# A change to a kernel

A Trainium2 kernel in raw Bass. Each change is traced through the code before it is run; then its result is given, and at the end why.

## The inputs

The reference program's inputs, by name, type and shape:

~~~text
L0_attn_x: float32 [8, 1024, 256]
L0_attn_w_qkva: float32 [768, 256]
L0_attn_gamma: float32 [256]
L0_ffn_router_w: float32 [256, 8]
L0_ffn_w0_kernel: float32 [8, 256, 1368]
L0_ffn_w1_kernel: float32 [8, 256, 1368]
L0_ffn_wo_kernel: float32 [8, 1368, 256]
~~~

## The kernel

This version passes the check below. Parts that the changes do not touch are left out, as marked.

~~~python
from contextlib import ExitStack
import numpy as np
import concourse.bass as bass
from concourse import mybir
F32 = mybir.dt.float32
F32R = mybir.dt.float32r
BF16 = mybir.dt.bfloat16
I32 = mybir.dt.int32
ALU = mybir.AluOpType
ACT = mybir.ActivationFunctionType
AXX = mybir.AxisListType.X
P = 128
# ... lines 13 to 21 left out
        self.value = value
    def plus(self, n):
        return Turn(self.value + n)
    @property
    def parity(self):
        return self.value % 2
    def ring(self, n):
        return self.value % n
def wait(eng, sem, turn, per, more):
    if turn.value * per + more > 0:
        eng.wait_ge(sem, turn.value * per + more)
class Chain:
    def __init__(self, eng, sem, per):
        self.eng, self.sem, self.per = eng, sem, per
    def begin(self, turn, done=0):
        self.turn, self.n = turn, done
    def link(self, instruction):
        self.n += 1
        instruction.then_inc(self.sem, 1)
        wait(self.eng, self.sem, self.turn, self.per, self.n)
    def end(self):
        assert self.n == self.per, (self.n, self.per)
def lines(ap):
    return ap.rearrange("p (i q c) -> p q i c", q=4, c=4)
def build(nc, x_in, w_qkva, gamma_in, router_in, w0_in, w1_in, wo_in, out):
    G, S, D = x_in.shape
    E, _, H = w0_in.shape
    CAP = (2 * S // E + 3) // 4 * 4
    KD = D // P
    TILES = S // P
    HT = TILES // 2
# ... lines 53 to 59 stand in the diff
    PW = D // NB
    GT1, GT2, EX1, TOK, SRC = range(5)
    ESLOTS = G * CAP
    NSLOT = E * ESLOTS
    FT = ESLOTS // T
    FJ = T // P
    NTOK = G * S
    UCOL = 2 * KD * P
    WCOL = UCOL + D
    STAGES = 4
    XSLOTS = 3
    XG = TILES * D
# ... lines 72 to 77 stand in the diff
    with ExitStack() as ctx:
        def sb(name, shape, dt=F32):
            return ctx.enter_context(nc.sbuf_tensor(name, shape, dt))
        def sem(name):
            return ctx.enter_context(nc.semaphore(name))
        xring = sb("xring", [P, XSLOTS * XG])
        rows2 = sb("rows2", [P, 2, FJ, D])
        rows = sb("rows", [P, 2, TILES, D])
        sb("lead", [P, LEAD])
        xn = sb("xn", [P, HT, D])
        def ahead(name):
            sb(name + "_lead", [P, P - AHEAD - 4])
            tile = sb(name, [P, 2 * KD * T + 8], F32R)[:, 4:4 + 2 * KD * T]
            sb(name + "_tail", [P, AHEAD - 4])
            return tile.rearrange("p (b k t) -> p b k t", b=2, k=KD)
        xThi = ahead("xThi")
        xTlo = ahead("xTlo")
        wThi = sb("wThi", [P, KD, 3 * D], F32R)
        wTlo = sb("wTlo", [P, KD, 3 * D], F32R)
        sig = sb("sig", [P, KD, T])
        y = sb("y", [P, 2, KD, T])
        z = sb("z", [P, 2, KD, T])
        x2nT = sb("x2nT", [P, KD, T])
        whi = sb("whi", [P, HC, UCOL], F32R)
        wlo = sb("wlo", [P, HC, UCOL], F32R)
        wo = sb("wo", [P, HC, 2, D], F32R)
        stage = sb("stage", [P, STAGES, WCOL])
        hhi = sb("hhi", [P, 3, T], F32R)
        hlo = sb("hlo", [P, 3, T], F32R)
        ident = sb("ident", [P, P])
        before = sb("before", [P, P], BF16)
# ... lines 109 to 121 left out
        st2 = sb("st2", [P, 2, HT, 6])
        mv2 = sb("mv2", [P, 2, HT, 2])
        ve2 = sb("ve2", [P, 2, HT])
        sc2 = sb("sc2", [P, 2, HT])
        nb2 = sb("nb2", [P, 2, HT])
        mx = sb("mx", [P, TILES])
        dl = sb("dl", [P, TILES, E])
        ex = sb("ex", [P, TILES, E])
        sm = sb("sm", [P, TILES])
        rs = sb("rs", [P, TILES])
        raw = sb("raw", [P, TILES, E])
        eq = sb("eq", [P, TILES, E])
        gate = sb("gate", [P, 2, TILES])
        top = sb("top", [P, 2, TILES])
        mask = sb("mask", [P, 2, TILES + 1, E], BF16)
        cnt1 = sb("cnt1", [P, E])
        pos = sb("pos", [P, 2, TILES, E])
        psel = sb("psel", [P, 2, TILES])
        slotf = sb("slotf", [P, 2, TILES])
        sloti = sb("sloti", [P, RING, 2, TILES], I32)
        part = sb("part", [P, FJ, D])
        gsel = sb("gsel", [P, 2, FJ])
        gslot = sb("gslot", [P, 2, FJ])
        records = sb("records", [P, RING, TILES, REC])
        slot_records = sb("slot_records", [P, FT, FJ, REC])
        fill = sb("fill", [P, 2, FJ, REC])
        zero = sb("zero", [P, D // P])
        wraw = rows[:, 0].rearrange("p j c -> p (j c)")[:, 0:NCH * D].rearrange("p (c d) -> p c d", c=NCH)
# ... lines 150 to 155 stand in the diff
            return 16 * NB * NB * ((n - FT) // 2 + 1)
        bank = [ctx.enter_context(nc.psum_tensor(f"bank{i}", [P, 512], F32)) for i in range(8)]
        tA = bank[0:2]
        pa, pkv, pq = bank[2], bank[3], bank[4]
        tC = bank[5:7]
        lg = bank[7][:, 0:TILES * E]
        cum = bank[7][:, 128:128 + 2 * (TILES + 1) * E].rearrange("p (k t e) -> p k t e", k=2, e=E)
        tot = cum[:, 0, TILES, :]
        tr = bank[0]
        yb = [bank[4], bank[1], bank[5], bank[7]]
        def in_drain(e, t):
            return e == 0 and t < 2
        KEPT = range(5, HC)
        SPARE = {5: 0, 6: 1, 7: 2}
        assert (HC, KEPT[-1], UCOL) == (11, 10, T)
        def final(e, t):
            return e == E - 1 and t == FT - 1
        def h_high(e, t, hc):
            if final(e, t) and hc in SPARE:
                return whi[:, SPARE[hc], :]
            return hhi[:, hc % 3, :]
        def h_low(e, t, hc):
            if final(e, t) and hc in SPARE:
                return wlo[:, SPARE[hc], :]
            return hlo[:, hc % 3, :]
        WQ_ORDER = (1, 2, 0)
        def wq_raw(n):
            return (bank[5], bank[6], bank[4])[n][:, :].rearrange("p (k c) -> p k c", k=KD)
        def wq_part(w, n):
            return w[:, :, WQ_ORDER[n] * D:(WQ_ORDER[n] + 1) * D]
        def up_gate(e, t, hc):
            return bank[2] if (HC * t + hc) % 2 == 0 or in_drain(e, t) else bank[6]
        def up_value(e, t, hc):
            return bank[3]
# ... lines 190 to 220 left out
        split_hi = sem("split_hi")
        split_lo = sem("split_lo")
        a_done = sem("a_done")
        kv_done = sem("kv_done")
        q_done = sem("q_done")
        sig_done = sem("sig_done")
        scan_done = sem("scan_done")
        z_done = sem("z_done")
        back = sem("back")
        x1_done = sem("x1_done")
        stats2 = sem("stats2")
        pow2 = sem("pow2")
        fac2 = sem("fac2")
        norm2 = sem("norm2")
        x1_stored = [sem(f"x1_stored{h}") for h in range(2)]
        t2 = sem("t2")
        x2nT_done = sem("x2nT_done")
        logits = sem("logits")
        shifted = sem("shifted")
        exps = sem("exps")
        masks = sem("masks")
        counted = sem("counted")
        cum_read = sem("cum_read")
        routed = sem("routed")
        scattered = [[sem(f"scattered{h}{p}") for p in range(2)] for h in range(2)]
        w_staged = [sem(f"w_staged{i}") for i in range(STAGES)]
        w_hi0 = sem("w_hi0")
        w_split0 = sem("w_split0")
# ... lines 249 to 254 stand in the diff
        fx_hi = sem("fx_hi")
        fx_lo = sem("fx_lo")
        gate_done = sem("gate_done")
        part_done = sem("part_done")
        up0 = sem("up0")
        up1 = sem("up1")
        gelu_done = sem("gelu_done")
        mul_done = sem("mul_done")
        h_hi = sem("h_hi")
        h_lo = sem("h_lo")
        down = sem("down")
        y_read = sem("y_read")
        added = sem("added")
        rows_free = sem("rows_free")
        rows_done = sem("rows_done")
        final_rows = sem("final_rows")
        block = ctx.enter_context(nc.Block())
        def xslot(g, h, j, n=1):
            at = (g.value % XSLOTS) * XG + (h * HT + j) * D
            return xring[:, bass.ds(at, n * D)]
        def pipeline(stage_fn):
            for i in range(-2, G):
                stage_fn(Turn(i))
        before_last, last_group = Turn(G - 2), Turn(G - 1)
        SCATTERED = 16 * 2 * HT
        def wait_scattered(eng, g, h):
            if g.value >= RING:
                eng.wait_ge(scattered[h][g.parity], SCATTERED * ((g.value - RING) // 2 + 1))
        def live(i, ahead):
            return 0 <= i.value + ahead < G
        def experts(eng, fn):
# ... lines 286 to 307 stand in the diff
        def _(sync):
            def ring_half(g, h):
                at = (g.value % XSLOTS) * XG + h * HT * D
                return xring[:, bass.ds(at, HT * D)].rearrange("p (j c) -> p j c", j=HT)
            def load_x(g, h):
                if g.value >= XSLOTS:
                    wait(sync, x1_stored[h], g, 16, -16 * (XSLOTS - 1))
                    wait(sync, norm2, g, 2, -2 * XSLOTS + h + 1)
                wait(sync, x_loaded[h], g, 16, 0)
                sync.dma_start(
                    ring_half(g, h),
                    x_in[bass.ds(g.value, 1), h * T:(h + 1) * T, :].rearrange("o (j p) c -> p (o j) c", p=P),
                ).then_inc(x_loaded[h], 16)
            def store_x1(g, h):
                wait(sync, x1_done, g, 2, h + 1)
                wait(sync, x1_stored[h], g, 16, 0)
                sync.dma_start(
                    out[bass.ds(g.value, 1), h * T:(h + 1) * T, :].rearrange("o (j p) c -> p (o j) c", p=P),
                    ring_half(g, h),
                ).then_inc(x1_stored[h], 16)
            def first_weights(a, b):
                for hc in range(a, b):
                    sync.wait_ge(w_split0, chunk_before(hc) + 1)
                    weight_loads(sync, 0, hc)
            def store_x2(g, h):
                wait(sync, norm2, g, 2, h + 1)
                wait(sync, x2_stored[h], g, 16, 0)
                at = g.parity * S + h * T
                sync.dma_start(x2_rows[g.value // 2][at:at + T, :].rearrange("(j p) c -> p j c", p=P),
                               rows[:, g.parity, h * HT:(h + 1) * HT, :]).then_inc(x2_stored[h], 16)
            def empty_slots():
                tile_slots = slots[0:NSLOT, :].rearrange("(e t p j) c -> t p e (j c)", e=E, t=FT, j=FJ)
                for t in range(FT):
                    src = fill[:, t // 2, :, :].rearrange("p j c -> p (j c)")
                    sync.dma_start(tile_slots[t], src.unsqueeze(1).to_broadcast([P, E, FJ * REC])).then_inc(emptied, 16)
# ... lines 343 to 362 left out
            for hc in range(STAGES):
# ... lines 364 to 374 left out
            def load_records(e, t):
# ... lines 376 to 381 left out
                src = slots[0:NSLOT, :].rearrange("(e s) c -> e s c", e=E)[bass.ds(e, 1), t * T:(t + 1) * T, :]
                sync.dma_start(slot_records[:, t], src.rearrange("o (p j) c -> p (o j) c", p=P)).then_inc(
# ... lines 384 to 401 left out
            def expert(e, last):
                for t in range(FT):
                    if e > 0 and t == 0:
                        load_records(e, FT - 1)
                    elif t > 0 and not last:
                        load_records(e + 1, t - 1)
                    if t == FT - 1 and not last:
                        for hc in range(HC):
                            sync.wait_ge(w_split, HC * e + HC + chunk_before(hc) + 1)
                            weight_loads(sync, e + 1, hc)
                            if hc == STAGES:
                                move_pieces(FT * e + t + 2)
                    elif FT <= FT * e + t + 2 < FT * E:
# ... lines 415 to 418 left out
        def _(pool):
# ... lines 420 to 464 left out
            def scatter(a, b):
                for n in range(a, b):
# ... lines 467 to 469 left out
                    elif (n - a) % 2 == 0:
# ... lines 471 to 473 left out
                    for k in range(2):
                        pool.indirect_dma_start(
                            slots[:, :], bass.IndirectOffsetOnAxis(sloti[:, g.ring(RING), k, t:t + 1], 0),
                            records[:, g.ring(RING), t, :], None).then_inc(scattered[t // HT][g.parity], 16)
            def gather(e, t):
# ... lines 479 to 487 left out
                for j in range(FJ):
                    idx = slot_records[:, t, j, SRC:SRC + 1].bitcast(I32)
                    pool.indirect_dma_start(rows2[:, p, j, :], None, x2_rows[t][:, :],
                                            bass.IndirectOffsetOnAxis(idx, 0)).then_inc(rows_loaded[p], 16)
# ... lines 492 to 528 left out
            def adds(e, t):
                for j in range(FJ):
                    pool.wait_ge(y_read, FT * FJ * e + FJ * t + j + 1 + FJ)
                    idx = slot_records[:, t, j, TOK:TOK + 1].bitcast(I32)
                    pool.indirect_dma_start(out_rows, bass.IndirectOffsetOnAxis(idx, 0),
                                            ysb[:, t % 2, j, :], None, compute_op=ALU.add).then_inc(added, 16)
# ... lines 535 to 537 left out
            def expert(e, last):
                for t in range(FT):
# ... lines 540 to 543 left out
                    elif not last:
# ... lines 545 to 553 left out
        def _(act):
# ... lines 555 to 572 left out
            def split1(g, h):
# ... lines 574 to 576 left out
                for k in range(KD):
                    act.activation(xThi[:, h, k, :], tA[k][:, :], ACT.Copy, scale=gamma[:, k:k + 1]).then_inc(split_hi, 1)
# ... lines 579 to 586 left out
            def read_t2(g, h):
                wait(act, t2, g, 2, h + 1)
                wait(act, logits, g, 2, h)
                for k in range(KD):
                    act.activation(x2nT[:, k, :], tC[k][:, :], ACT.Copy).then_inc(x2nT_done, 1)
# ... lines 592 to 594 left out
            def projection_weights(n):
                act.wait_ge(wq_t, n + 1)
                act.activation(wq_part(wThi, n), wq_raw(n), ACT.Copy).then_inc(wq_hi, 1)
            def first_weights(hc):
                staged(act, 0, hc)
                act.activation(whi[:, hc, :], stage[:, hc % STAGES, 0:UCOL], ACT.Copy)
                act.activation(wo[:, hc, 0, :], stage[:, hc % STAGES, UCOL:WCOL], ACT.Copy).then_inc(w_hi0, 1)
            def prepare(e, t, k):
                if e == 0:
                    act.wait_ge(ft, KD * t + k + 1)
                    act.activation(xThi[:, t % 2, k, :], tr[:, :], ACT.Copy).then_inc(fx_hi, 1)
                else:
                    act.wait_ge(turned, KD * FT * (e - 1) + KD * t + k + 1)
                    act.activation(xThi[:, t % 2, k, :], rowsT[:, k, :], ACT.Copy).then_inc(fx_hi, 1)
# ... lines 609 to 645 left out
                    prepare(0, 0, 1)
                if C:
                    read_t2(i.plus(-1), 1)
                if A:
                    normalise1(i.plus(1), 1)
                for hc in first:
                    first_weights(hc)
            pipeline(step)
            act.wait_ge(scan_done, 4 * G)
            def drain(t, hc):
                if (t, hc) == (0, 1):
                    exponent(before_last)
                if (t, hc) == (0, 7):
                    normalise2(last_group, 0)
                if (t, hc) == (0, 8):
                    read_t2(last_group, 0)
                if (t, hc) == (0, 9):
                    normalise2(last_group, 1)
                if (t, hc) == (0, 10):
                    read_t2(last_group, 1)
                if (t, hc) == (1, 1):
                    exponent(last_group)
            def next_weights(e, hc):
                staged(act, e + 1, hc)
                act.wait_ge(down, HC * FT * e + HC * (FT - 1) + hc + 1 + FREE_DOWN)
                act.activation(whi[:, hc, :], stage[:, hc % STAGES, 0:UCOL], ACT.Copy)
                act.activation(wo[:, hc, 0, :], stage[:, hc % STAGES, UCOL:WCOL], ACT.Copy).then_inc(w_hi, 1)
            def expert(e, last):
# ... lines 674 to 684 stand in the diff
                            user = c - 6
                        if not (final(e, t) and hc in SPARE):
                            act.wait_ge(down, HC * FT * e + user + 1 + FREE_DOWN)
                        act.activation(h_high(e, t, hc)[0:n, :], hf[0:n, hc % 2, :], ACT.Copy).then_inc(h_hi, 1)
                        if hc in PREPARE and (t < FT - 1 or not last):
                            prepare(*(e, t + 1) if t < FT - 1 else (e + 1, 0), PREPARE.index(hc))
                        if e == 0:
                            drain(t, hc)
                        if fetch and hc >= 3:
                            next_weights(e, hc - 3)
                        if e > 0 and t == 0 and hc < 3:
                            next_weights(e - 1, HC - 3 + hc)
                    act.wait_ge(gate_done, FT * e + t + 1)
                    act.wait_ge(y_read, FJ * (FT * e + t + 1))
                    if final(e, t):
                        act.wait_ge(rows_free, FT * e + t + 1)
                    if (e, t) == (0, 0):
                        for h in range(2):
                            act.wait_ge(x1_stored[h], 16 * G)
                    for j in range(FJ):
                        if final(e, t):
                            act.wait_ge(final_rows, j + 1)
                        elif j == FJ - 1:
                            act.wait_ge(down, HC * FT * e + HC * (t + 1) + FREE_DOWN)
                        else:
                            filled = j // 2 * 2 + 2 if in_drain(e, t) else j + 1
                            act.wait_ge(rows_done, (FJ - 1) * (FT * e + t) + min(filled, FJ - 1))
                        if in_drain(e, t) or final(e, t):
                            if j == FJ // 2 and not final(e, t):
                                act.wait_ge(down, HC * FT * e + HC * (t + 1) + FREE_DOWN)
                            act.activation(ysb[:, t % 2, j, :], y_half(e, t, j), ACT.Copy,
                                           scale=gslot[:, t % 2, j:j + 1]).then_inc(y_read, 1)
                        else:
                            act.activation(part[:, j, :], yb[j][:, D:2 * D], ACT.Copy,
# ... lines 719 to 721 left out
        def _(dve):
            dve.sem_inc(w_split, HC)
            dve.sem_inc(mul_done, FREE_MUL)
# ... lines 725 to 742 left out
            def factors1(g):
                wait(dve, pow1, g, 1, 3)
                dve.scalar_tensor_tensor(out=nb1[:, g.parity], in0=mv1[:, :, :, 0], scalar=-1.0, in1=sc1[:, g.parity],
                                         op0=ALU.mult, op1=ALU.mult).then_inc(fac1, 1)
# ... lines 747 to 749 left out
            def factors_half(g, h):
                dve.wait_ge(pow1, 2 * g.value + h + 1)
                dve.scalar_tensor_tensor(out=nb1[:, g.parity, h, :], in0=mv1[:, h, :, 0], scalar=-1.0,
                                         in1=sc1[:, g.parity, h, :], op0=ALU.mult, op1=ALU.mult).then_inc(fac1, 1)
            def split1(g, h, k):
                wait(dve, split_hi, g, 4, 2 * h + k + 1)
                dve.scalar_tensor_tensor(out=xTlo[:, h, k, :], in0=tA[k][:, :], scalar=gamma[:, k:k + 1],
                                         in1=xThi[:, h, k, :].bitcast(F32), op0=ALU.mult,
                                         op1=ALU.subtract).then_inc(split_lo, 1)
            def scan(g, h, ch):
# ... lines 760 to 762 left out
                dve.tensor_tensor_scan(y[:, h, ch, :], sig[:, ch, :], pkv[:, :],
                                       0.0 if h == 0 else y[:, 0, ch, T - 1:T], ALU.mult, ALU.add).then_inc(scan_done, 1)
            def outputs(g, h, ch):
# ... lines 766 to 769 left out
                dve.tensor_tensor(z[:, h, ch, :], pq[:, :], y[:, h, ch, :], ALU.mult).then_inc(z_done, 1)
            def residual(g, h, m):
                wait(dve, back, g, 2, h + 1)
                at = xslot(g, h, 2 * m, 2)
                ins = dve.tensor_tensor(at, at, tC[m][:, :], ALU.add)
# ... lines 775 to 787 left out
            def variance2(g, h):
                wait(dve, stats_chain2, g, 4, 2 * h + 2)
                dve.tensor_scalar(ve2[:, h, :], mv2[:, h, :, 1], LN_EPS, None, ALU.add).then_inc(stats2, 1)
            def factors2(g, h):
                wait(dve, pow2, g, 2, h + 1)
                dve.scalar_tensor_tensor(out=nb2[:, h, :], in0=mv2[:, h, :, 0], scalar=-1.0, in1=sc2[:, h, :],
                                         op0=ALU.mult, op1=ALU.mult).then_inc(fac2, 1)
# ... lines 795 to 804 left out
            def choice(g, n):
# ... lines 806 to 808 left out
                elif n == 2:
# ... lines 810 to 814 left out
                elif n == 1:
                    dve.tensor_tensor(dl[:, :, :], lg3, over_experts(mx[:, :]), ALU.subtract).then_inc(shifted, 1)
                elif n == 2:
                    dve.reduce_sum(sm[:, :], ex[:, :, :], AXX).then_inc(choose_chain, 1)
                elif n == 3:
                    dve.reciprocal(rs[:, :], sm[:, :]).then_inc(choose_chain, 1)
                elif n == 4:
                    dve.tensor_tensor(raw[:, :, :], ex[:, :, :], over_experts(rs[:, :]), ALU.mult).then_inc(choose_chain, 1)
                elif n in (5, 11):
                    dve.reduce_max(gate[:, k, :], p[:, :, :], AXX).then_inc(choose_chain, 1)
                elif n in (6, 12):
                    dve.tensor_tensor(eq[:, :, :], p[:, :, :], over_experts(gate[:, k, :]),
                                      ALU.is_equal).then_inc(choose_chain, 1)
                elif n in (7, 13):
                    dve.tensor_tensor(dl[:, :, :], eq[:, :, :], ranks, ALU.mult).then_inc(choose_chain, 1)
                elif n in (8, 14):
                    dve.reduce_max(top[:, k, :], dl[:, :, :], AXX).then_inc(choose_chain, 1)
                elif n == 9:
                    dve.tensor_tensor(first_mask, dl[:, :, :], over_experts(top[:, 0, :]),
                                      ALU.is_equal).then_inc(choose_chain, 1)
                elif n == 10:
                    dve.scalar_tensor_tensor(out=flat(ex[:, :, :]), in0=flat(first_mask), scalar=0.0,
                                             in1=flat(raw[:, :, :]), op0=ALU.is_equal,
                                             op1=ALU.mult).then_inc(choose_chain, 1)
# ... lines 839 to 844 left out
            def placing(g, n):
# ... lines 846 to 850 left out
                elif n == 1:
                    dve.tensor_tensor(pos[:, 0, :, :], cum[:, 0, 0:TILES, :], first_mask, ALU.mult)
                elif n == 2:
                    wait(dve, place_chain, g, 7, 1)
                    dve.tensor_tensor(pos[:, 1, :, :], cum[:, 1, 0:TILES, :],
                                      cnt1[:, :].unsqueeze(1).to_broadcast([P, TILES, E]),
                                      ALU.add).then_inc(cum_read, 1)
                elif n == 3:
                    wait(dve, cum_read, g, 1, 1)
                    dve.tensor_tensor(pos[:, 1, :, :], pos[:, 1, :, :], second_mask, ALU.mult).then_inc(place_chain, 1)
                elif n == 4:
# ... lines 862 to 864 left out
                elif n == 5:
# ... lines 866 to 868 left out
                    dve.scalar_tensor_tensor(out=row_gates, in0=psel[:, :, :], scalar=float(CAP), in1=gate[:, :, :],
                                             op0=ALU.is_lt, op1=ALU.mult).then_inc(place_chain, 1)
                elif n == 6:
                    dve.scalar_tensor_tensor(out=slotf[:, :, :], in0=top[:, :, :], scalar=-float(ESLOTS),
                                             in1=psel[:, :, :], op0=ALU.mult, op1=ALU.add).then_inc(place_chain, 1)
                elif n == 7:
                    wait(dve, place_chain, g, 7, 5)
                    dve.scalar_tensor_tensor(out=slotf[:, :, :].rearrange("p k t -> p (k t)"),
                                             in0=slotf[:, :, :].rearrange("p k t -> p (k t)"),
                                             scalar=float(E * ESLOTS + g.value * CAP), in1=dump[:, g.parity],
                                             op0=ALU.add, op1=ALU.subtract).then_inc(place_chain, 1)
                elif n == 8:
                    wait(dve, place_chain, g, 7, 6)
                    dve.scalar_tensor_tensor(out=slotf[:, :, :], in0=row_gates, scalar=0.0, in1=slotf[:, :, :],
                                             op0=ALU.not_equal, op1=ALU.mult).then_inc(place_chain, 1)
                elif n == 9:
                    wait(dve, place_chain, g, 7, 7)
                    dve.tensor_tensor(sloti[:, g.ring(RING)].rearrange("p k t -> p (k t)"),
                                      slotf[:, :, :].rearrange("p k t -> p (k t)"), dump[:, g.parity], ALU.add)
                elif n == 10:
                    dve.tensor_scalar(row[:, :, EX1], top[:, 0, :], -1.0, float(E), ALU.mult, ALU.add)
                else:
                    dve.tensor_scalar(row[:, :, TOK].bitcast(I32), tokid[:, :], float(g.value * S), None,
                                      ALU.add).then_inc(routed, 1)
            def projection_weights(n):
                if n == 0:
                    dve.wait_ge(wq_t, 1)
                    dve.tensor_copy(wq_part(wThi, 0), wq_raw(0)).then_inc(wq_first, 1)
                    dve.wait_ge(wq_first, 1)
                else:
                    dve.wait_ge(wq_hi, n)
                dve.tensor_tensor(wq_part(wTlo, n), wq_raw(n), wq_part(wThi, n).bitcast(F32),
                                  ALU.subtract).then_inc(wq_lo, 1)
            def gates(e, t):
                dve.wait_ge(records_loaded[t], 16 * (e + 1))
                record = slot_records[:, t]
                dve.scalar_tensor_tensor(out=gsel[:, 0, :], in0=record[:, :, EX1], scalar=expert_no[:, :],
                                         in1=record[:, :, GT1], op0=ALU.is_equal, op1=ALU.mult)
                in_gate.begin(Turn(e), t)
                in_gate.link(dve.scalar_tensor_tensor(out=gsel[:, 1, :], in0=record[:, :, EX1],
                                                      scalar=expert_no[:, :], in1=record[:, :, GT2],
                                                      op0=ALU.not_equal, op1=ALU.mult))
                dve.tensor_tensor(gslot[:, t % 2, :], gsel[:, 0, :], gsel[:, 1, :], ALU.add).then_inc(gate_done, 1)
            def prepare(e, t, k):
                p = t % 2
                dve.wait_ge(fx_hi, KD * FT * e + KD * t + k + 1)
                dve.tensor_tensor(xTlo[:, p, k, :], tr[:, :] if e == 0 else rowsT[:, k, :],
                                  xThi[:, p, k, :].bitcast(F32), ALU.subtract).then_inc(fx_lo, 1)
            def turn_rows(e, t, k):
                n, p = FT * e + t, t % 2
# ... lines 919 to 928 stand in the diff
                statistics1(Turn(0), 0)
                spread1(Turn(0), 0)
                variance_half(Turn(0), 0)
                factors_half(Turn(0), 0)
                projection_weights(0)
                statistics1(Turn(0), 1)
                spread1(Turn(0), 1)
                variance_half(Turn(0), 1)
                dve.wait_ge(consts_loaded, 32)
                for k in range(KD):
                    split1(Turn(0), 0, k)
                factors_half(Turn(0), 1)
                projection_weights(1)
                projection_weights(2)
                statistics1(Turn(1), 0)
                spread1(Turn(1), 0)
                variance_half(Turn(1), 0)
            def step(i):
                S, A, B, C, Dg = (live(i, n) for n in (2, 1, 0, -1, -2))
                first, ahead, back1, back2 = i.plus(2), i.plus(1), i.plus(-1), i.plus(-2)
                if C:
                    residual(back1, 0, 0)
                    residual(back1, 0, 1)
                if A and i.value > 0:
                    statistics1(ahead, 1)
                    spread1(ahead, 1)
                    variance1(ahead)
                if C:
# ... lines 957 to 968 left out
                elif A:
# ... lines 970 to 1078 left out
                            choose(before_last, 10 + j, 11 + j)
                if (t, hc) == (0, 7):
                    spread2(last_group, 1)
                    choose(before_last, 13, 14)
                    variance2(last_group, 1)
                if (t, hc) == (0, 8):
                    choose(before_last, 14, 16)
                    factors2(last_group, 1)
                if (t, hc) == (0, 9):
                    place(before_last, 0, 4)
                if (t, hc) == (0, 10):
                    place(before_last, 4, 12)
                if (t, hc) == (1, 0):
                    choose(last_group, 0, 2)
                if (t, hc) == (1, 2):
                    choose(last_group, 2, 9)
                if (t, hc) == (1, 3):
                    choose(last_group, 9, 16)
                if (t, hc) == (1, 5):
                    place(last_group, 0, 4)
                if (t, hc) == (1, 6):
                    place(last_group, 4, 12)
            def rows_out(e, t):
                dve.wait_ge(rows_free, FT * e + t + 1)
                for j in range(FJ):
                    dve.wait_ge(part_done, FJ * (FT * e + t - 2) + j + 1)
                    dve.scalar_tensor_tensor(out=ysb[:, t % 2, j, :], in0=y_half(e, t, j),
                                             scalar=gslot[:, t % 2, j:j + 1], in1=part[:, j, :],
# ... lines 1107 to 1126 stand in the diff
                        if e == 0:
                            drain(t, hc)
                        if hc in TURN and FT <= FT * e + t + 1 < E * FT:
                            turn_rows(*divmod(FT * e + t + 1, FT), TURN.index(hc))
                        if hc == PREPARE[0] and t < FT - 1:
                            gates(e, t + 1)
                        elif hc == PREPARE[0] and not last:
                            in_gate.begin(Turn(e), FT)
                            in_gate.link(dve.tensor_scalar(expert_no[:, :], expert_no[:, :], 1.0, None, ALU.add))
                            gates(e + 1, 0)
                        if hc in PREPARE and (t < FT - 1 or not last):
                            prepare(*(e, t + 1) if t < FT - 1 else (e + 1, 0), PREPARE.index(hc))
                        if fetch and hc >= 3:
                            next_weights(e, hc - 3)
                        if e > 0 and t == 0 and hc < 3:
                            next_weights(e - 1, HC - 3 + hc)
                    if not (in_drain(e, t) or final(e, t)):
                        rows_out(e, t)
            experts(dve, expert)
        @block.tensor
        def _(pe):
            pe.sem_inc(down, FREE_DOWN)
            pe.wait_ge(consts_made, 1)
            PARTS = ((0, 0), (0, 1), (1, 0))
            PROJECTED = ((0, 0), (1, 0), (0, 1))
            def third(g, h, ch, part):
                n = 2 * h + ch
                if (g.value, n) == (0, 0):
# ... lines 1155 to 1165 left out
                elif part == "kv":
# ... lines 1167 to 1171 left out
            def project(dst, which, h, ch, parts=(0, 3)):
                cols = slice((which * KD + ch) * P, (which * KD + ch + 1) * P)
                for m in range(*parts):
                    wp, xp = PROJECTED[m]
                    for k in range(KD):
                        last = pe.matmul(lines(dst[:, :]), (wThi, wTlo)[wp][:, k, cols],
                                         lines((xThi, xTlo)[xp][:, h, k, :]),
# ... lines 1179 to 1192 left out
            def transpose_back(g, h):
# ... lines 1194 to 1198 left out
                for j in range(HT):
                    for k in range(KD):
                        at = (j % 2) * D + k * P
                        last = pe.transpose(tC[j // 2][:, at:at + P], z[:, h, k, j * P:(j + 1) * P], ident[:, :])
# ... lines 1203 to 1213 left out
            def route(g, h):
# ... lines 1215 to 1218 left out
                for j in range(HT):
                    for k in range(KD):
                        at = (h * HT + j) * E
                        last = pe.matmul(lg[:, at:at + E], x2nT[:, k, j * P:(j + 1) * P], router[:, k, :],
# ... lines 1223 to 1293 left out
                    prepare(0, 0, 1)
                if C:
                    transpose2(i.plus(-1), 1)
                third(i, 1, 1, "q")
            pipeline(step)
            def drain(t, hc):
                if (t, hc) == (0, 0):
                    route(before_last, 1)
                if (t, hc) == (0, 1):
                    transpose_back(last_group, 0)
                if (t, hc) == (0, 3):
                    transpose_back(last_group, 1)
                if (t, hc) == (0, 8):
                    transpose2(last_group, 0)
                if (t, hc) == (0, 9):
                    count(before_last)
                if (t, hc) == (0, 10):
                    route(last_group, 0)
                    transpose2(last_group, 1)
                if (t, hc) == (1, 0):
                    route(last_group, 1)
                if (t, hc) == (1, 4):
                    count(last_group)
            pe.wait_ge(w_split0, HC)
            def up_chunk(e, t, hc):
                c = HC * t + hc
                if t == 0:
                    pe.wait_ge(w_split, HC * e + hc + 1)
                if hc == 0:
                    pe.wait_ge(fx_lo, KD * FT * e + KD * (t + 1))
                user = bank_user(e, t, hc)
                if HC * FT * e + user + 1 > 0:
                    pe.wait_ge(gelu_done, HC * FT * e + user + 1)
                else:
# ... lines 1328 to 1337 stand in the diff
                if (e, t, hc) == (0, 0, 0):
# ... lines 1339 to 1344 stand in the diff
                        last = pe.matmul(lines(up_value(e, t, hc)[:, :]), (whi, wlo)[wp][:, hc, at:at + P],
                                         lines((xThi, xTlo)[xp][:, t % 2, k, :]),
# ... lines 1347 to 1353 stand in the diff
                    pe.matmul(lines(y_half(e, t, j)), high, lines(wo[0:n, hc, 0, :]),
                              start=hc == 0 and (final(e, t) or j % 2 == 0), stop=False, skip_group_check=True)
                    pe.matmul(lines(y_half(e, t, j)), high, lines(wo[0:n, hc, 1, :]),
                              start=False, stop=False, skip_group_check=True)
                else:
                    pe.matmul(lines(yb[j][:, :]), high, lines(wo[0:n, hc, :, :].rearrange("p s c -> p (s c)")),
                              start=hc == 0, stop=end, skip_group_check=True)
                return pe.matmul(lines(y_half(e, t, j)), low, lines(wo[0:n, hc, 0, :]),
                                 start=False, stop=end, skip_group_check=True)
            def down_chunk(e, t, hc):
                pe.wait_ge(h_lo, HC * FT * e + HC * t + hc + 1)
                if hc == 0:
                    pe.wait_ge(y_read, FT * FJ * e + FJ * t + FJ)
                if (e, t, hc) == (0, 0, 0):
                    pe.wait_ge(z_done, 4 * G)
                if (e, t, hc) == (0, 2, 0):
                    pe.wait_ge(cum_read, G)
                for j in range(FJ):
                    last = down_block(e, t, hc, j)
                    if hc == HC - 1 and j < FJ - 1:
                        last.then_inc(rows_done, 1)
                last.then_inc(down, 1)
            def down_rows():
                e, t = E - 1, FT - 1
                done = HC * FT * e + HC * t
                pe.wait_ge(h_lo, done + HC - 1)
                for j, chunks in ((0, KEPT[:-1]), (1, KEPT[:2])):
                    for hc in chunks:
                        down_block(e, t, hc, j)
                pe.wait_ge(h_lo, done + HC)
                for j, chunks in enumerate((KEPT[-1:], KEPT[2:], KEPT, KEPT)):
# ... lines 1385 to 1421 left out
~~~

## The check

Each version is built for the chip and then run in the instruction-level simulator with its race detector on. The run must end, and the outputs must be finite and agree with the reference within bounds. A version can fail by a data race, a semaphore race, a deadlock, NaN or inf, wrong values, a read of memory that it has not written, or a refusal by the build. The simulator fills memory that was never written with NaN and refuses most reads of bytes that still belong to an earlier tile.

## Change 1, to the kernel above

~~~diff
--- before.py
+++ after.py
@@ -53,7 +53,10 @@
     T = HT * P
     NCH = 3 * D // P
     HC = -(-H // P)
-    HLAST = H - (HC - 1) * P
+    SHORT = 8
+    HS = H - (HC - 1) * P
+    HF, HR = HS // 32 * 32, HS % 32
+    GATE_REST = HF + 32
     REC = 8
     RING = 4
     NB = P // 32
@@ -72,6 +75,7 @@
     LEAD = 96
     AHEAD = 12
     assert (G, KD, TILES, FT, T, FJ) == (8, 2, 8, 4, 512, 4) and E * 16 <= P
+    assert HF == P // 2 and 0 < HR and GATE_REST + HR <= P
     slots = nc.dram_tensor("slots", [NSLOT + 4 * S, REC], F32, kind="Internal").ap()
     x2_rows = [nc.dram_tensor(f"x2_rows{t}", [2 * S + 1, D], F32, kind="Internal").ap() for t in range(FT)]
     out_rows = out.rearrange("g s c -> (g s) c")
@@ -150,6 +154,13 @@
         ysb = xring[:, 0:2 * FJ * D].rearrange("p (b j c) -> p b j c", b=2, j=FJ)
         gel = sig
         hf = y[:, 0]
+        value_low, value = y[0:HF, 1, 0, :], y[0:HF, 1, 1, :]
+        def columns(hc):
+            return P if hc != SHORT else HS
+        def first_column(hc):
+            return hc * P - (P - HS if hc > SHORT else 0)
+        def short_blocks(w):
+            return w.rearrange("p (b c) -> p b c", b=2 * KD)
         rowsT = xn[:, :, :].rearrange("p j c -> p (j c)").rearrange("p (k t) -> p k t", k=KD)
         pieces = rows[:, 0].rearrange("p j c -> p (j c)").rearrange("p (b j s c) -> p b j s c", b=2, j=FJ, s=NB)
         def moved(n):
@@ -249,6 +260,8 @@
         w_hi = sem("w_hi")
         w_split = sem("w_split")
         rows_loaded = [sem(f"rows_loaded{i}") for i in range(2)]
+        low_copied = sem("low_copied")
+        value_made = sem("value_made")
         ft = sem("ft")
         pieces_moved = [sem(f"pieces_moved{i}") for i in range(2)]
         turned = sem("turned")
@@ -286,22 +299,31 @@
             for e in range(E):
                 fn(e, e == E - 1)
         def weight_loads(sync, e, hc):
-            n = P if hc < HC - 1 else HLAST
-            c = slice(hc * P, hc * P + n)
+            n, at = columns(hc), first_column(hc)
+            c = slice(at, at + n)
             s = hc % STAGES
-            for k, w in enumerate((w0_in, w1_in)):
+            if hc == SHORT:
                 order = "o (k p) h -> p (o k) h" if e == 0 else "o (p k) h -> p (o k) h"
-                src = w[bass.ds(e, 1), :, c].rearrange(order, p=P)
-                dst = stage[:, s, k * KD * P:(k + 1) * KD * P].rearrange("p (k h) -> p k h", k=KD)[:, :, 0:n]
-                sync.dma_start(dst, src).then_inc(w_staged[s], 16)
+                blocks = short_blocks(stage[:, s, 0:UCOL])
+                for w, b, to, a, m in ((w0_in, 0, 0, 0, HF), (w1_in, 0, HF, HF, HR),
+                                       (w0_in, 0, GATE_REST, HF, HR), (w1_in, KD, 0, 0, HF)):
+                    sync.dma_start(blocks[:, b:b + KD, to:to + m],
+                                   w[bass.ds(e, 1), :, at + a:at + a + m].rearrange(order, p=P)).then_inc(
+                                       w_staged[s], 16)
+            else:
+                for k, w in enumerate((w0_in, w1_in)):
+                    order = "o (k p) h -> p (o k) h" if e == 0 else "o (p k) h -> p (o k) h"
+                    src = w[bass.ds(e, 1), :, c].rearrange(order, p=P)
+                    dst = stage[:, s, k * KD * P:(k + 1) * KD * P].rearrange("p (k h) -> p k h", k=KD)[:, :, 0:n]
+                    sync.dma_start(dst, src).then_inc(w_staged[s], 16)
             sync.dma_start(stage[0:n, s, 2 * KD * P:WCOL],
                            wo_in[bass.ds(e, 1), c, :].rearrange("o h m -> h (o m)")).then_inc(w_staged[s], 16)
-        per_stage = [len(range(s, HC, STAGES)) for s in range(STAGES)]
         first_chunks = {-1: (0,), 0: (1, 2), 1: (3, 4), 2: (5, 6), 3: (7,), 4: (8,), 5: (9,), 6: (10,)}
         assert HC == 11
         def staged(eng, e, hc):
             s = hc % STAGES
-            eng.wait_ge(w_staged[s], 48 * per_stage[s] * e + 48 * (hc // STAGES + 1))
+            loads = [5 if c == SHORT else 3 for c in range(s, HC, STAGES)]
+            eng.wait_ge(w_staged[s], 16 * (sum(loads) * e + sum(loads[:hc // STAGES + 1])))
         def chunk_before(hc):
             return hc - STAGES if hc >= STAGES else max(c for c in range(HC) if c % STAGES == hc) - HC
         @block.sync
@@ -674,11 +696,18 @@
                 for t in range(FT):
                     fetch = t == FT - 1 and not last
                     for hc in range(HC):
-                        n = P if hc < HC - 1 else HLAST
+                        n = columns(hc)
                         c = HC * t + hc
                         act.wait_ge(up0, HC * FT * e + c + 1)
-                        act.activation(gel[0:n, hc % 2, :], up_gate(e, t, hc)[0:n, :],
-                                       ACT.Gelu_apprx_tanh).then_inc(gelu_done, 1)
+                        if hc == SHORT:
+                            act.activation(gel[0:HF, hc % 2, :], up_gate(e, t, hc)[0:HF, :], ACT.Gelu_apprx_tanh)
+                            act.activation(gel[HF:n, hc % 2, :], up_gate(e, t, hc)[GATE_REST:GATE_REST + HR, :],
+                                           ACT.Gelu_apprx_tanh).then_inc(gelu_done, 1)
+                            act.wait_ge(up1, HC * FT * e + c + 1)
+                            act.activation(value_low, up_value(e, t, hc)[HF:2 * HF, :], ACT.Copy).then_inc(low_copied, 1)
+                        else:
+                            act.activation(gel[0:n, hc % 2, :], up_gate(e, t, hc)[0:n, :],
+                                           ACT.Gelu_apprx_tanh).then_inc(gelu_done, 1)
                         act.wait_ge(mul_done, HC * FT * e + c + 1 + FREE_MUL)
                         user = c - 3 if hc >= 3 else c - hc - HC + max(q for q in range(HC) if q % 3 == hc)
                         if final(e, t) and hc in KEPT:
@@ -919,10 +948,18 @@
                 dve.wait_ge(pieces_moved[p], moved(n))
                 blocks = pieces[:, p].rearrange("p j s c -> p (j s c)").rearrange("p (n i k) -> p k n i", i=32, k=KD)
                 dve.transpose(rowsT[:, k, :].rearrange("p (n i) -> p n i", i=32), blocks[:, k]).then_inc(turned, 1)
+            def low_weights(hc):
+                n = UCOL if hc != SHORT else KD * P
+                dve.tensor_tensor(wlo[:, hc, 0:n], stage[:, hc % STAGES, 0:n], whi[:, hc, 0:n].bitcast(F32),
+                                  ALU.subtract)
+                if hc == SHORT:
+                    high = short_blocks(whi[:, hc, :])[:, KD:2 * KD]
+                    raw_value = short_blocks(stage[:, hc % STAGES, 0:UCOL])[:, KD:2 * KD]
+                    dve.tensor_tensor(high[:, :, HF:2 * HF], raw_value[:, :, 0:HF], high[:, :, 0:HF].bitcast(F32),
+                                      ALU.subtract)
             def first_weights(hc):
                 dve.wait_ge(w_hi0, hc + 1)
-                dve.tensor_tensor(wlo[:, hc, :], stage[:, hc % STAGES, 0:UCOL], whi[:, hc, :].bitcast(F32),
-                                   ALU.subtract)
+                low_weights(hc)
                 dve.tensor_tensor(wo[:, hc, 1, :], stage[:, hc % STAGES, UCOL:WCOL], wo[:, hc, 0, :].bitcast(F32),
                                    ALU.subtract).then_inc(w_split0, 1)
             def first_steps():
@@ -1107,20 +1144,29 @@
                                              op0=ALU.mult, op1=ALU.add).then_inc(y_read, 1)
             def next_weights(e, hc):
                 dve.wait_ge(w_hi, HC * e + hc + 1)
-                dve.tensor_tensor(wlo[:, hc, :], stage[:, hc % STAGES, 0:UCOL], whi[:, hc, :].bitcast(F32),
-                                  ALU.subtract)
+                low_weights(hc)
                 dve.tensor_tensor(wo[:, hc, 1, :], stage[:, hc % STAGES, UCOL:WCOL], wo[:, hc, 0, :].bitcast(F32),
                                   ALU.subtract).then_inc(w_split, 1)
             def expert(e, last):
                 for t in range(FT):
                     fetch = t == FT - 1 and not last
                     for hc in range(HC):
-                        n = P if hc < HC - 1 else HLAST
+                        n = columns(hc)
                         c = HC * t + hc
                         dve.wait_ge(gelu_done, HC * FT * e + c + 1)
                         dve.wait_ge(up1, HC * FT * e + c + 1)
-                        dve.tensor_tensor(hf[0:n, hc % 2, :], up_value(e, t, hc)[0:n, :], gel[0:n, hc % 2, :],
-                                          ALU.mult).then_inc(mul_done, 1)
+                        if hc == SHORT:
+                            dve.tensor_tensor(hf[HF:n, hc % 2, :], up_gate(e, t, hc)[HF:n, :], gel[HF:n, hc % 2, :],
+                                              ALU.mult)
+                            dve.wait_ge(low_copied, FT * e + t + 1)
+                            dve.tensor_tensor(value, up_value(e, t, hc)[0:HF, :], value_low,
+                                              ALU.add).then_inc(value_made, 1)
+                            dve.wait_ge(value_made, FT * e + t + 1)
+                            dve.tensor_tensor(hf[0:HF, hc % 2, :], value, gel[0:HF, hc % 2, :],
+                                              ALU.mult).then_inc(mul_done, 1)
+                        else:
+                            dve.tensor_tensor(hf[0:n, hc % 2, :], up_value(e, t, hc)[0:n, :], gel[0:n, hc % 2, :],
+                                              ALU.mult).then_inc(mul_done, 1)
                         dve.wait_ge(h_hi, HC * FT * e + c + 1)
                         dve.tensor_tensor(h_low(e, t, hc)[0:n, :], hf[0:n, hc % 2, :], h_high(e, t, hc)[0:n, :].bitcast(F32),
                                           ALU.subtract).then_inc(h_lo, 1)
@@ -1328,10 +1374,11 @@
                     pe.wait_ge(sig_done, 4 * G)
                 if (e, t, hc) == (0, 2, 1):
                     pe.wait_ge(x2nT_done, 4 * G)
+                n = P if hc != SHORT else GATE_REST + HR
                 for m, (wp, xp) in enumerate(PARTS):
                     for k in range(KD):
                         at = k * P
-                        last = pe.matmul(lines(up_gate(e, t, hc)[:, :]), (whi, wlo)[wp][:, hc, at:at + P],
+                        last = pe.matmul(lines(up_gate(e, t, hc)[0:n, :]), (whi, wlo)[wp][:, hc, at:at + n],
                                          lines((xThi, xTlo)[xp][:, t % 2, k, :]),
                                          start=m == 0 and k == 0, stop=m == 2 and k == KD - 1)
                 last.then_inc(up0, 1)
@@ -1339,6 +1386,16 @@
                     pe.wait_ge(scan_done, 4 * G)
                 else:
                     pe.wait_ge(mul_done, HC * FT * e + c + FREE_MUL)
+                if hc == SHORT:
+                    for xp, n in ((0, 2 * HF), (1, HF)):
+                        for k in range(KD):
+                            at = (KD + k) * P
+                            last = pe.matmul(lines(up_value(e, t, hc)[0:n, :]), whi[:, hc, at:at + n],
+                                             lines((xThi, xTlo)[xp][:, t % 2, k, :]),
+                                             start=xp == 0 and k == 0, stop=xp == 1 and k == KD - 1,
+                                             skip_group_check=True)
+                    last.then_inc(up1, 1)
+                    return
                 for m, (wp, xp) in enumerate(PARTS):
                     for k in range(KD):
                         at = (KD + k) * P
@@ -1347,7 +1404,7 @@
                                          start=m == 0 and k == 0, stop=m == 2 and k == KD - 1)
                 last.then_inc(up1, 1)
             def down_block(e, t, hc, j):
-                n = P if hc < HC - 1 else HLAST
+                n = columns(hc)
                 high, low = (h(e, t, hc)[0:n, j * P:(j + 1) * P] for h in (h_high, h_low))
                 end = hc == HC - 1
                 if in_drain(e, t) or final(e, t):
~~~

### Trace

1. The hunks, in order.
 - Constants: `HLAST` gives way to `SHORT = 8`, `HS`, `HF`, `HR`, `GATE_REST = HF + 32`. The assert fixes HF at 64, so HS = 64+HR with HR at most 31, and GATE_REST = 96.
 - Views: `value_low` and `value` in `y[0:64, 1]`; helpers `columns`, `first_column`, `short_blocks`.
 - Semaphores: `low_copied`, `value_made`.
 - `weight_loads`: chunk 8 takes four gate/value DMAs plus the wo DMA; `staged` recounts.
 - ACT `expert`: chunk 8 has two gelus and a copy of up_value[64:128].
 - DVE: `low_weights`, and chunk 8's product in three instructions.
 - PE: chunk 8's gate has 96+HR output rows, its value uses whi only; `down_block` uses `columns`.

2. Weights and indices. Is H covered once? Chunk 8 starts at 1024 and holds 64+HR columns; chunk 9 starts at 1152-(128-HS) = 1024+HS; chunk 10 follows 128 later and ends at 1280+HS = H. Gate blocks of chunk 8 hold w0 low at 0:64, w1 rest at 64:64+HR, w0 rest at 96:96+HR. The gap between them carries bytes left in stage slot 0 by chunks 0 and 4, which were loaded whole. Those gap rows of the result are not read by the printed chunk-8 code. Coverage is exact.

3. `staged`: slot 0 has loads [3, 3, 5]. For e=0, chunk 8 waits 16*11 = 176; e=1, chunk 0 waits 16*(11+3) = 224; e=1, chunk 8 waits 352. The DMAs issued are 3+3+5 per expert, each +16. Slots 1, 2 and 3 keep 3 per chunk. The counts match.

4. `low_weights(8)` first writes wlo columns 0:256. Then it writes whi value columns 64:128 of each block from `raw_value[:, :, 0:HF]` minus `high[:, :, 0:HF]`. Is whi settled? ACT wrote the whole row, then wo with `.then_inc(w_hi, 1)` (`w_hi0` for e=0), and DVE waits on that first. PE waits `w_split` or `w_split0`, raised by the following wo instruction on the same DVE queue. Stage slot 0 is reloaded only after `w_split` or `w_split0` of the chunk before it. wlo[:, 8, 256:512] is left unwritten; PE's chunk-8 value path reads only whi, and SPARE uses rows 0 to 2. Closed.

5. The value sum. With xp=0, n=128 rows: rows 0:64 get hi·xhi, rows 64:128 get lo·xhi. With xp=1, n=64: hi·xlo adds to rows 0:64. The `start` of the first matmul clears all four quadrants of bank 3, and later matmuls accumulate. ACT copies rows 64:128 to `value_low`, DVE adds, so the three products match the old PARTS. The last `stop` names only rows 0:64, and `skip_group_check=True` is on these matmuls. Whether the builder objects to chunk 9's next `start` is not shown, and the Trainium skill gives `last_mm` no hardware effect.

6. Operands. gelu reads PSUM rows from 96, HR of them, and writes SBUF rows from 64. The add and the rest product each have one PSUM input and one SBUF input; `value` and gel both start at partition 0. Nothing here gives DVE two PSUM tensors, which the Trainium skill's PSUM page warns about.

7. Semaphore cycle? At chunk 8 ACT waits `up1` = c+1. PE's chunk-8 value matmuls wait `mul_done` for chunk 7, which DVE raises before it waits for `h_hi`; ACT already needed that one to leave chunk 7. DVE then waits `low_copied` = FT*e+t+1: 1, 2, 3, 4 for e=0, one increment per tile. No cycle among the printed waits.

8. `value_low` reuses y[:, 1]. Does ACT overwrite scan output too soon? ACT left chunk 7 only after `mul_done` for it, raised on DVE's queue behind the pipeline that made y and z. For the next tile ACT has passed chunk 8's `mul_done`, after DVE's read of `value_low`. The printed code closes this.

9. Bank 3 release: PE's next value matmuls wait `mul_done`. ACT's copy precedes `low_copied`, which DVE awaits before its own product and increment. Both readers are covered.

10. The up_gate bank. Formerly only ACT read it, so `gelu_done` meant it was free. Now DVE reads it after `gelu_done`: `hf[HF:n, hc % 2, :], up_gate(e, t, hc)[HF:n, :]`. Does PE's next write into that bank wait for DVE? For tiles outside the drain, banks alternate by c: t=2, hc=8 gives c=30, bank 2; c=31 uses bank 6; c=32 returns to bank 2. Before c=32, PE's value part of c=31 waits `mul_done` for c=30, and the rest product sits ahead of that increment on DVE. Ordered there.

11. For e=0, t<2 the `in_drain(e, t)` clause makes up_gate bank 2 for every chunk. At t=0, chunk 8 fills bank 2 and raises up0 to 9. Chunk 9's gate matmuls also target bank 2. Their printed guard is `pe.wait_ge(gelu_done, HC * FT * e + user + 1)`; the wait `mul_done ... + c + FREE_MUL` comes only afterwards, before the value matmuls. `bank_user` is not printed, but gelu_done of 9 at most is needed for chunk 8's gelu, and a wait for that gelu_done cannot cover chunk 8's DVE read.

12. Follow the schedule. ACT's second gelu raises gelu_done to 9. DVE may still be in chunk 7's `h_lo` work, or waiting for up1 = 9. PE finishes chunk 8's value and raises up1 to 9, which releases DVE's read of bank 2 rows 64:64+HR. PE then comes to chunk 9 with gelu_done already 9. Its first matmul has start=True over 128 rows of bank 2, quadrant 2 included. Nothing printed orders DVE's read against it.

13. Could a down chunk between them order it? The PE expert order is left out. `down_chunk` for hc=8 waits `h_lo` of chunk 8, which would order the read if it came before up chunk 9. But hhi is a ring of three, and chunk 9's value has its own mul_done wait for chunk 8, which would be idle in that order; downs therefore look to lag the ups. A down of chunk 7 or earlier waits only h_lo of 8, raised before DVE's chunk-8 product. The hazard stands, again at t=1.

14. Weighing. Weights, counts and arithmetic hold. The fault is a PSUM read by DVE in bank 2, unordered with chunk 9's gate matmuls in the drain tiles; engines are independent, and the Trainium skill calls for semaphores guarding PSUM by bank and quadrant. The race detector should report it before any comparison of values. The remaining doubt is the unprinted order of up and down chunks. The forecast is a data race.

Verdict before the run: it fails with a data race (chance of passing: 9 in 100).

### Result

The version failed with a data race.

~~~text
PsumBankConflict: PSUM bank conflict (core 0): DVE READ(bank2) and the earlier PE WRITE(bank2) both use PSUM bank 2, partitions 64-95, and nothing orders them: the earlier instruction is PE instruction #1352 and engine DVE is only synchronized with PE instructions through #1326.
Prior Instruction I-11531 :  PE Matmult out=[dt.float32@bank2_set:[[512, 128], [4, 4], [16, 32], [1, 4]]] in=[dt.float32r@xThi_set+516:[[2056, 128], [4, 4], [16, 32], [1, 4]], dt.float32r@wlo_set+4736:[[5632, 128], [1, 128]]] start_tensor_calc=False stop_tensor_calc=True tile_size=(128, 128) tile_position=(0, 0)  update:S[up0]++1
Current Instruction I-6988 : DVE TensorTensor wait:S[up1]>=9 out=[dt.float32@y_set+131072:[[2048, 24], [1, 512]]] in=[dt.float32@bank2_set+32768:[[512, 24], [1, 512]], dt.float32@sig_set+65536:[[1024, 24], [1, 512]]] op=AluOpType.mult 
~~~

## Trying a fix

Steps 11 and 12 found this. The reader is chunk 8's rest product (`up1` >= 9, partitions 64 to 87); PE #1352, `wlo` offset 4736 = 9*512+128, ends chunk 9's gate. PE must await chunk 8's `mul_done` before that gate in both drain tiles.

~~~diff
--- before.py
+++ after.py
@@ -1375,4 +1375,6 @@
                 if (e, t, hc) == (0, 2, 1):
                     pe.wait_ge(x2nT_done, 4 * G)
+                if in_drain(e, t) and hc == SHORT + 1:
+                    pe.wait_ge(mul_done, HC * FT * e + c + FREE_MUL)
                 n = P if hc != SHORT else GATE_REST + HR
                 for m, (wp, xp) in enumerate(PARTS):
~~~

The rest product precedes chunk 8's `mul_done` on DVE, so the wait orders its bank 2 read before chunk 9's gate at t=0 and t=1. Chunk 9's value matmuls already await the same count, and chunk 8's product needs nothing of chunk 9's gate, so no cycle appears. Outside the drain the banks alternate. The remaining risk is a second fault behind the first, such as the partial `stop` in bank 3 or the numerical bounds. Chance of passing: 85 in 100.

The patched version passed the check.

The run passes: nothing is reported for chunk 9's gate, and no second fault shows. The patched version was not run on a chip. The patch cures the fault by ordering the read before the overwrite. It orders slightly more than bank 2 needs, since `mul_done` also covers the value sum and low product, so chunk 9's gate no longer overlaps those in the two drain tiles. The t=1 wait was not tested alone.

## Why change 1 failed

Each engine that reads a PSUM bank must be ordered, directly or through other waits, before another engine's next write into the quadrants that it reads. Before the change `gelu_done` sufficed because only ACT read the gate bank. A chip could give wrong values: the PSUM page named in step 6 says a same-bank, same-quadrant overlap of two engines raises an error and mostly gives the reader wrong data (not run).

The trace in hindsight. Steps 10 to 12 decided it, and they hold. The message names chunk 9's last gate matmul where step 12 followed the first; both belong to the same unguarded group. Step 11 did not need the left-out `bank_user`, since no `gelu_done` count that PE can await there comes after DVE's read. Step 13 rested on the left-out PE expert order, and its lag of the downs was a guess; the result settles that nothing ordered the read at t=0. The t=1 repeat was not seen to fail; the patched version guards both tiles. Step 5's doubt about chunk 9's next `start` is settled for the check, as the patched version keeps those lines and passes.

To carry over. When a change gives a second engine a read of a PSUM bank, check under each choice of bank that the next write into the same quadrants is ordered after that read, by its own wait or through earlier ones. A semaphore that the first reader raises without having waited for the second reader does not give that order.
